# A change to a kernel

A Trainium2 kernel in Tile. Each change is traced through the code before it is run; then its result is given, and at the end why.

## The inputs

The reference program's inputs, by name, type and shape:

~~~text
x: float32 [4, 64, 128, 128]
L0_conv_fg_w1: float32 [16, 64]
L0_conv_fg_w2: float32 [64, 16]
L0_conv_q_w: float32 [64, 64]
L0_conv_q_b: float32 [64]
L0_conv_sr1_w: float32 [64, 64, 8, 8]
L0_conv_sr1_b: float32 [64]
L0_conv_ln1_g: float32 [64]
L0_conv_ln1_b: float32 [64]
L0_conv_kv1_w: float32 [64, 128]
L0_conv_kv1_b: float32 [128]
L0_conv_sr2_w: float32 [64, 64, 16, 16]
L0_conv_sr2_b: float32 [64]
L0_conv_ln2_g: float32 [64]
L0_conv_ln2_b: float32 [64]
L0_conv_kv2_w: float32 [64, 128]
L0_conv_kv2_b: float32 [128]
L0_conv_dw_w: float32 [64, 1, 3, 3]
L0_conv_proj_w: float32 [64, 64]
L0_conv_proj_b: float32 [64]
L1_conv_gn1_w: float32 [64]
L1_conv_gn1_b: float32 [64]
L1_conv_afno_w1: float32 [2, 4, 16, 16]
L1_conv_afno_b1: float32 [2, 4, 16]
L1_conv_afno_w2: float32 [2, 4, 16, 16]
L1_conv_afno_b2: float32 [2, 4, 16]
L1_conv_gn2_w: float32 [64]
L1_conv_gn2_b: float32 [64]
L1_conv_fe_w: float32 [64, 64]
L1_conv_fe_b: float32 [64]
L1_conv_g1_w: float32 [128, 64]
L1_conv_g1_b: float32 [128]
L1_conv_bn1_g: float32 [128]
L1_conv_bn1_b: float32 [128]
L1_conv_bn1_rm: float32 [128]
L1_conv_bn1_rv: float32 [128]
L1_conv_ca_w1: float32 [8, 128]
L1_conv_ca_b1: float32 [8]
L1_conv_ca_w2: float32 [128, 8]
L1_conv_ca_b2: float32 [128]
L1_conv_g2_w: float32 [64, 128]
L1_conv_g2_b: float32 [64]
L1_conv_bn2_g: float32 [64]
L1_conv_bn2_b: float32 [64]
L1_conv_bn2_rm: float32 [64]
L1_conv_bn2_rv: float32 [64]
L1_conv_g3_w: float32 [16, 64]
L1_conv_g3_b: float32 [16]
L1_conv_shared_w: float32 [2, 64, 64]
L1_conv_shared_b: float32 [2, 64]
L1_conv_expert_w: float32 [16, 64, 64]
L1_conv_expert_b: float32 [16, 64]
L2_conv_w1: float32 [64, 64, 20, 20]
L3_conv_spa_in_w: float32 [256, 64]
L3_conv_spa_conv_w: float32 [128, 1, 4]
L3_conv_spa_conv_b: float32 [128]
L3_conv_spa_xproj_w: float32 [36, 128]
L3_conv_spa_dt_w: float32 [128, 4]
L3_conv_spa_dt_b: float32 [128]
L3_conv_spa_A_log: float32 [128, 16]
L3_conv_spa_D: float32 [128]
L3_conv_spa_out_w: float32 [64, 128]
L3_conv_spe_in_w: float32 [32, 8]
L3_conv_spe_conv_w: float32 [16, 1, 4]
L3_conv_spe_conv_b: float32 [16]
L3_conv_spe_xproj_w: float32 [33, 16]
L3_conv_spe_dt_w: float32 [16, 1]
L3_conv_spe_dt_b: float32 [16]
L3_conv_spe_A_log: float32 [16, 16]
L3_conv_spe_D: float32 [16]
L3_conv_spe_out_w: float32 [8, 16]
L3_conv_spa_gn_w: float32 [64]
L3_conv_spa_gn_b: float32 [64]
L3_conv_spe_gn_w: float32 [64]
L3_conv_spe_gn_b: float32 [64]
L3_conv_att_w: float32 [2]
~~~

## The kernel

This version passes the check below. Parts that the changes do not touch are left out, as marked.

~~~python
from contextlib import ExitStack, contextmanager
import ml_dtypes
import numpy as np
import concourse.bass as bass
import concourse.tile as tile
from concourse import mybir
F32 = mybir.dt.float32
BF16 = mybir.dt.bfloat16
AF = mybir.ActivationFunctionType
ALU = mybir.AluOpType
AX = mybir.AxisListType
PSUM = bass.MemoryType.PSUM
DRAM = bass.MemoryType.DRAM
NB, C, N = 4, 64, 128
HW = N * N
NM = 20
KEYS = 320
NE, TOPK = 16, 4
NS = 16
KW = 65
ZC = 33
RUN = 60
CW = KW + 4
RZ = CW * N
CR = 7
# ... lines 26 to 29 left out
class Pack:
    def __init__(self):
        self.parts, self.at, self.n = [], {}, 0
    def add(self, name, a):
        a = np.asarray(a, np.float32)
        a = a.reshape(a.shape[0], -1) if a.ndim != 1 else a.reshape(-1, 1)
        self.at[name] = (a.shape[0], self.n, a.shape[1])
        self.parts.append(a)
        self.n += a.shape[1]
    def array(self):
        out = np.zeros((128, self.n), np.float32)
        for (rows, c0, w), a in zip(self.at.values(), self.parts):
            out[:rows, c0 : c0 + w] = a
        return out
def both(a):
    return np.concatenate([a, a], 0)
def blocks(a, n):
    out = np.zeros((n * a.shape[0], n * a.shape[1]), np.float32)
    for i in range(n):
        out[i * a.shape[0] : (i + 1) * a.shape[0], i * a.shape[1] : (i + 1) * a.shape[1]] = a
    return out
def spread(a, n):
    out = np.zeros((a.shape[0], n, a.shape[1], n), np.float32)
    for i in range(n):
        out[:, i, :, i] = a
    return out.reshape(a.shape[0] * n, a.shape[1] * n)
def head_cols(a):
    out = np.zeros(a.shape[:-1] + (4, 32), np.float32)
    out[..., :16] = a.reshape(a.shape[:-1] + (4, 16))
    return out.reshape(a.shape[:-1] + (128,))
def mode_order():
    out = []
    for t in range(4):
        one = [(2 * t + 1 + a, p) for a in range(2) for p in range(NM)]
        out.append(one + [((-q) % NM, (-p) % NM) for q, p in one] + [((0, 10, 9, 11)[t], p) for p in range(NM)])
    return out
def transform_tables():
    t = {}
    i = np.arange(N, dtype=np.float64)
    th = 2 * np.pi / N
    ang = lambda a, b: th * np.outer(a, b)
    ar, ai = np.arange(65), np.arange(1, 64)
    t["fh"] = np.concatenate([np.cos(ang(i, ar)), -np.sin(ang(i, ai))], 1)
# ... lines 73 to 81 stand in the diff
    t["hcos"], t["hsin"] = c32, s32
    by_32 = np.arange(N).reshape(2, 2, 32).transpose(1, 0, 2).reshape(N)
    t["zr"] = np.concatenate([c32.T, -s32.T], 0)[:, by_32]
    t["zi"] = np.concatenate([s32.T, c32.T], 0)[:, by_32]
    a32 = np.where(k32 == 0, 1.0, 2.0)[:, None] / N
    t["iw"] = np.concatenate([a32 * c32.T, -a32 * s32.T], 0)
    m = np.arange(NM)
    cm, sm = np.cos(ang(i, m)), np.sin(ang(i, m))
    t["wl2"] = np.concatenate([cm, sm], 1)
    f = th * (m[:, None] + m[None, :])
    al2, be2 = 1 - np.sin(f), np.cos(f)
    r1 = cm[:, None, :] * al2[None] - sm[:, None, :] * be2[None]
    r2 = -sm[:, None, :] * al2[None] - cm[:, None, :] * be2[None]
    neg = (-m) % NM
    for name, r in (("r1", r1), ("r2", r2)):
        t[name] = r
        t[name + "n"] = r[:, neg][:, :, neg]
    ker = np.exp(-0.5 * np.arange(-4, 5, dtype=np.float32) ** 2)
# ... lines 100 to 106 left out
    mask = (np.abs(np.fft.fftfreq(N)) <= 0.25).astype(np.float64)
    gs = blur(N)
    c1, s1 = np.cos(ang(i, m + 1)), np.sin(ang(i, m + 1))
    ht = [cm, -sm, -s1, -c1]
    wt = [cm, sm, c1, s1]
    g = np.stack([(gs @ a).T for a in ht], 1)
    wi = np.stack([((gs @ a) * mask[:, None]).T for a in wt], 0)
    t["gq"] = np.zeros((100, N, 32))
    t["wiq"] = np.zeros((4, 32, N))
    for quarter, rows in enumerate(mode_order()):
        for a in range(5):
            for i, (q, p) in enumerate(rows[20 * a : 20 * a + 20]):
                t["gq"][20 * a + i, :, a:20:5] = g[p].T
# ... lines 120 to 126 left out
    t["ident"] = np.eye(128)
    t["gm8"] = (c128[:, None] // 8 == c128[None] // 8) / 16.0
    last = CW * (N % CR)
# ... lines 130 to 134 left out
    share = np.where(np.arange(128) < 64, 1 - odd, odd)
    t["gme"] = np.stack([np.broadcast_to((c128[:, None] // 16 == b) * share[:, None] / 16.0, (128, 128)) for b in range(NB)], 1)
    t["goh"] = (c128[:, None] // 16 == np.arange(4)[None]).astype(np.float64)
    t["fold"] = (c128[:, None] == np.arange(C)[None]) / HW
    t["half"] = (c128[:, None] == np.arange(C)[None]) * 0.5
    p = np.arange(128)
    t["mine"] = p[:, None] // 64 + np.array([[0.0, 2.0]])
    e = np.arange(NE)
    t["lt"] = np.broadcast_to((e[None, :] < e[:, None]).reshape(1, -1), (128, NE * NE))
    t["sg"] = np.where((p[:, None] >= 64) & (p[None] < 64), -1.0, 1.0)
    i64 = np.eye(64)
    t["hsum"] = np.block([[i64, i64], [i64, -i64]])
    t["hneg"] = np.block([[-i64, i64], [i64, i64]])
    return t
def layouts(inp):
    tb = transform_tables()
    L0 = {k[8:]: np.asarray(v) for k, v in inp.items() if k.startswith("L0_conv_")}
    L1 = {k[8:]: np.asarray(v) for k, v in inp.items() if k.startswith("L1_conv_")}
# ... lines 153 to 162 stand in the diff
    a.add("projb", both(L0["proj_b"]))
    for i in ("1", "2"):
        a.add("kvk" + i, head_cols(L0[f"kv{i}_w"][:, :C]))
        a.add("kvv" + i, L0[f"kv{i}_w"][:, C:])
        kb = head_cols(L0[f"kv{i}_b"][:C]).reshape(4, 32).copy()
        kb[:, 16] = 4.0
        a.add("kb" + i, kb.reshape(128))
        a.add("vb" + i, L0[f"kv{i}_b"][C:])
        a.add("srb" + i, np.broadcast_to(L0[f"sr{i}_b"], (128, C)))
        a.add("lng" + i, L0[f"ln{i}_g"])
        a.add("lnb" + i, L0[f"ln{i}_b"])
    a.add("dw", L0["dw_w"].reshape(C, 9))
    sr1 = L0["sr1_w"].reshape(C, C, 8, 4, 2).transpose(4, 1, 2, 3, 0)
    out["sr1"] = np.ascontiguousarray(sr1.reshape(128, 32, C))
    sr2 = L0["sr2_w"].reshape(C, C, 16, 8, 2).transpose(4, 1, 2, 3, 0)
    out["sr2"] = np.ascontiguousarray(sr2.reshape(128, 128, C))
    for k in ("w1t", "hcos", "hsin", "zr", "zi", "iw", "gm8", "fold", "half", "mine", "lt", "sg", "wl2", "hsum", "hneg"):
        a.add(k, both(tb[k]) if k == "iw" else tb[k])
    for i in ("1", "2"):
        w, bb = L1["afno_w" + i], L1["afno_b" + i].reshape(2, C)
        wr, wi = (np.zeros((C, C), np.float32) for _ in range(2))
        for n in range(4):
            at = slice(16 * n, 16 * n + 16)
            wr[at, at], wi[at, at] = w[0, n], w[1, n]
        a.add("aw" + i, np.concatenate([np.concatenate([wr, wi], 1), np.concatenate([wi, wr], 1)], 0))
# ... lines 188 to 194 left out
    a.add("fe", blocks(L1["fe_w"].T, 2))
    a.add("sh", both(np.concatenate([L1["shared_w"][s].T for s in range(2)], 1)))
    a.add("shb", L1["shared_b"].reshape(128))
    a.add("ew", both(L1["expert_w"].transpose(2, 0, 1)))
    a.add("eb", both(L1["expert_b"].T))
    for k in ("g1_w", "ca_w1", "ca_w2", "g2_w", "g3_w"):
        a.add(k, L1[k].T)
# ... lines 202 to 207 left out
    for rows in mode_order():
        for q, p in rows[:40] + rows[80:]:
            mw.append(np.concatenate([w1[:, :, p, q], w1[:, :, (-p) % NM, (-q) % NM]], 0))
# ... lines 211 to 222 left out
    for name, n in (("spa", 1), ("spe", 8)):
        w = {k[4:]: v for k, v in L3.items() if k.startswith(name + "_")}
        di, r = w["dt_w"].shape
        rep = lambda v: np.repeat(v, n, axis=0)
        groups = lambda m: m if n == 1 else np.einsum("cd,gh->gcdh", m, eye).reshape(n * m.shape[0], n * m.shape[1])
        inw = w["in_w"].T
        d.add(name + "_in", both(groups(inw[:, :di])))
        d.add(name + "_z", both(groups(inw[:, di:])))
        cw = rep(w["conv_w"][:, 0]).T
        for j in range(2):
            rows = [np.broadcast_to(cw[2 * j + i], (64, 128)) for i in range(2)]
            d.add(f"{name}_c{j}", np.concatenate(rows, 0))
# ... lines 235 to 237 left out
        d.add(name + "_dt", spread(w["dt_w"].T, n))
# ... lines 239 to 241 left out
        al = rep(w["A_log"]).reshape(8, 16, 2, 8)
        d.add(name + "_al", al.transpose(1, 3, 0, 2).reshape(128, 16))
        d.add(name + "_d", rep(w["D"]))
        ow = w["out_w"].T
# ... lines 246 to 249 left out
    for k in ("gm16w", "gme", "goh", "ident"):
# ... lines 251 to 255 left out
class Net:
    def __init__(self, tc, aps, at, out):
        self.tc, self.nc, self.d, self.at, self.out = tc, tc.nc, aps, at, out
        self.turn = 0
        self.pair = False
    def ps(self, tag):
        if tag == "pt":
            self.pair = not self.pair
            tag = "s" if self.pair else "pt"
        if tag == "s":
            return self.ps_pair()[:, :512]
        return self.bank(tag)
    def ps_pair(self):
        return self.psum.tile([128, 1024], F32, tag="s", name="ps_s", bufs=self.psbufs["s"])
    def mm(self, out, lhsT, rhs, start=True, stop=True):
        self.nc.tensor.matmul(out, lhsT, rhs, start=start, stop=stop)
    def move(self, out, in_):
# ... lines 273 to 275 left out
        else:
            self.nc.scalar.copy(out, in_)
    def unpack(self, pool, which):
        name = "pack_" + which
        t = pool.tile(list(self.d[name].shape), F32, name=name)
# ... lines 281 to 285 left out
    def norm_affine(self, pool, mv, gm, w, b, eps, rows=128):
        nc = self.nc
        n = mv.shape[0]
# ... lines 289 to 299 left out
        nc.scalar.activation(sd, p2[:rows, 0:1], AF.Sqrt, bias=eps[:rows])
# ... lines 301 to 309 left out
    def layers_0_to_2(self, x2s, x2k):
        tc, nc = self.tc, self.nc
        with ExitStack() as ctx:
            const = ctx.enter_context(tc.tile_pool(name="const", bufs=1))
# ... lines 314 to 320 left out
            with tc.tile_pool(name="big", bufs=4) as big, tc.tile_pool(name="srw", bufs=1) as srw:
                self.big = big
# ... lines 323 to 325 left out
                for b in range(NB):
                    with self.banks(f"a{b}", s=2, pt=2, m=2):
                        xf = self.spectral_gate(b)
                        kT, va, hold = self.keys_values(b, xf)
                    with self.banks(f"b{b}", s=3, pt=3, o=1, m=1):
                        xc = self.attention(b, xf, kT, va)
                    hold.close()
                    with self.banks(f"c{b}", s=2, pt=2, m=2):
                        self.fourier_mixing(b, xc)
                        self.experts(b, xc)
                        self.hartley(b, xc)
            with self.banks("d", s=2, pt=2, m=2):
                self.hartley_back(x2s, x2k)
    @contextmanager
    def banks(self, name, **bufs):
        with self.tc.tile_pool(name="psum_" + name, bufs=1, space=PSUM) as self.psum:
            self.psbufs = bufs
            yield
    def bank(self, tag):
# ... lines 345 to 352 stand in the diff
            f"p ({' '.join(names)}) -> p {' '.join(names)}", **{n: s for n, s in zip(names[1:], shape[2:])}
        ) if len(shape) > 2 else t
    def spectral_gate(self, b):
        nc, k = self.nc, self.k
        xh = self.big_tile(128, C, N)
        src = self.d["x"][b].rearrange("c h w -> h c w")
        for i in range(2):
            nc.sync.dma_start(xh[:, 32 * i : 32 * i + 32, :], src[:, 32 * i : 32 * i + 32, :])
        A = self.big_tile(128, N, C)
        for c4 in range(0, C, 4):
            p = self.ps("pt")
# ... lines 364 to 450 stand in the diff
            p = self.ps("pt")
            for i in range(4):
                w = 2 * (w4 + i)
                self.mm(p[:, 128 * i : 128 * i + 128], Cw[:, w : w + 2, :].rearrange("s w c -> s (w c)"), k("ih"))
            src = p.rearrange("p (w a i) -> p i a w", w=4, a=8)
            for a in range(2):
                self.move(xf[:, 8 * a : 8 * a + 8, :, w4 : w4 + 4], src[:, 8 * a : 8 * a + 8])
        return xf
    def keys_values(self, b, xf):
        nc, k = self.nc, self.k
        xflat = xf.rearrange("p i a w -> p (i a w)")
        sr2 = self.big_tile(128, 128, C)
        nc.scalar.dma_start(sr2, self.d["sr2"])
        hold = ExitStack()
        kp = hold.enter_context(self.tc.tile_pool(name=f"kv{b}", bufs=1))
        xsT = kp.tile([64, KEYS], F32, name="xsT")
        def normed(p, rows, path, at):
            xs = kp.tile([128, C], F32, name="xs", bufs=2)[:rows]
            nc.vector.tensor_tensor(xs, p[:rows, :C], k("srb" + path)[:rows], ALU.add)
            st = kp.tile([128, 6], F32, name="lnst", bufs=2)[:rows]
            nc.vector.bn_stats(st, xs)
            mv = kp.tile([128, 2], F32, name="lnmv", bufs=2)[:rows]
            nc.vector.bn_aggr(mv, st)
            sd = kp.tile([128, 1], F32, name="lnsd", bufs=2)[:rows]
            nc.scalar.activation(sd, mv[:, 1:2], AF.Sqrt, bias=self.eps[:rows])
            nc.vector.reciprocal(sd, sd)
            nc.vector.tensor_scalar(xs, xs, mv[:, 0:1], sd, ALU.subtract, ALU.mult)
            pt = self.ps("m")
            nc.tensor.transpose(pt[:C, :rows], xs, k("ident")[:rows, :rows])
            nc.vector.tensor_scalar(
                xsT[:, at : at + rows], pt[:C, :rows], k("lng" + path), k("lnb" + path), ALU.mult, ALU.add
# ... lines 482 to 499 left out
        pk, pv = self.ps("s"), self.ps("pt")
        for i, (at, n) in enumerate(((0, 256), (256, 64))):
# ... lines 502 to 506 left out
        for par in range(2):
            src = pv[:64, 128 * par : 128 * par + 128].rearrange("p (a w) -> p a w", a=8)
            nc.vector.tensor_scalar(vp[0][:, 1 + par : 16 + par : 2, 1:17], src, k("vb1"), None, ALU.add)
        src = pv[:64, 256:320].rearrange("p (a w) -> p a w", a=8)
        nc.vector.tensor_scalar(vp[1][:, 1:9, 1:9], src, k("vb2"), None, ALU.add)
        for i, (v, par, step, wd, at) in enumerate(
            ((vp[0], 0, 2, 16, 0), (vp[0], 1, 2, 16, 128), (vp[1], 0, 1, 8, 256))
        ):
            o = vd[:, at : at + 8 * wd].rearrange("p (a w) -> p a w", a=8)
            for tap in range(9):
                dy, dx = divmod(tap, 3)
                win = v[:, dy + par : dy + par + 7 * step + 1 : step, dx : dx + wd]
# ... lines 519 to 524 left out
            pt = self.ps("m")
            self.mm(pt[:rows, :C], vd[:, at : at + rows], k("ident")[:C, :C])
            nc.vector.tensor_copy(va[:rows, i, :, 0:16], pt[:rows, :C].rearrange("p (h d) -> p h d", h=4))
        return kT, va, hold
    def attention(self, b, xf, kT, va):
        nc, k = self.nc, self.k
        xc = self.big_tile(128, 64, N)
# ... lines 532 to 534 left out
        ring = [self.big_tile(128, 16, 512) for _ in range(2)]
        with self.tc.tile_pool(name=f"at{b}", bufs=2) as ap:
            qs, us, os, ns = {}, {}, {}, {}
            def slot(n, i):
                return ring[n % 2][:, i, :]
            def queries(n):
                ps = []
                for m in (n, n + 1):
                    wp, i2 = m % 2, m // 2
                    half = slice(64 * wp, 64 * wp + 64)
                    ps.append(self.bank("om"[wp]))
                    self.mm(ps[-1], k("qw")[half], xflat[half, 512 * i2 : 512 * i2 + 512])
                for m, p in enumerate(ps):
                    qs[n + m] = ap.tile([128, 512], F32, name="qT", bufs=4)
                    nc.scalar.activation(qs[n + m], p, AF.Identity, bias=k("qb"))
            def maxima(n, j, pair):
                ps = []
                for h in (2 * pair, 2 * pair + 1):
                    hd = slice(32 * h, 32 * h + 32)
                    ps.append(self.bank("s"))
                    self.mm(ps[-1][:, :KEYS], qs[n][hd, 128 * j : 128 * j + 128], kT[hd, :KEYS])
                for i, p in enumerate(ps):
                    at = 64 * pair + 32 * i + 16
                    nc.vector.tensor_reduce(self.nmz[n % 2][:, j, at : at + 1], p[:, :KEYS], AX.X, ALU.max, negate=True)
            def lowered(n):
                p = self.ps("m")
                for j in range(4):
                    nc.tensor.transpose(p[:, 128 * j : 128 * j + 128], self.nmz[n % 2][:, j, :], k("ident"))
                us[n] = ap.tile([128, 512], F32, name="uT")
                nc.vector.tensor_tensor(us[n], p, qs.pop(n), ALU.add)
            def weights(n, i):
                kt, pair = divmod(i, 2)
                rows = slice(0, 128 if kt < 2 else 64)
                ps = []
                for h in (2 * pair, 2 * pair + 1):
                    hd = slice(32 * h, 32 * h + 32)
                    ps.append(self.bank("pt"))
                    self.mm(ps[-1], kT[hd, 128 * kt : 128 * kt + 128], us[n][hd, :])
                for q, p in enumerate(ps):
                    nc.scalar.activation(slot(n, 2 * i + q)[rows], p[rows], AF.Exp)
            def sums(n, kt):
                if kt == 0:
                    os[n] = self.bank("o")
                rows = slice(0, 128 if kt < 2 else 64)
                for h in range(4):
                    self.mm(
                        os[n][32 * h : 32 * h + 32, :],
                        va[rows, kt, h, :],
                        slot(n, 4 * kt + h)[rows],
# ... lines 584 to 586 left out
                if kt == 2:
                    del us[n]
                    o = ap.tile([128, 512], F32, name="o")
                    nc.scalar.copy(o, os.pop(n))
                    os[n] = o
            def divided(n):
                p = self.ps("m")
                o = os.pop(n)
                for j in range(4):
                    nc.tensor.transpose(p[:, 128 * j : 128 * j + 128], o[:, 128 * j : 128 * j + 128], k("ident"))
# ... lines 597 to 600 left out
                nc.vector.tensor_tensor(
                    ns[n], v[:, :, 0:16], r.unsqueeze(2).to_broadcast([128, 16, 16]), ALU.mult
                )
            def turned(n):
                p = self.ps("m")
                v = ns.pop(n).rearrange("p (j h) d -> p j (h d)", j=4)
                for j in range(4):
                    nc.tensor.transpose(p[:C, 128 * j : 128 * j + 128], v[:, j, :], k("ident"))
                ns[n] = ap.tile([C, 512], F32, name="nT")
                nc.scalar.copy(ns[n], p[:C])
# ... lines 611 to 621 left out
            for n in range(32):
                do = lambda when, f, *a, n=n: todo.append((6 * n + when, len(todo), f, (n, *a)))
# ... lines 624 to 631 left out
                for kt, when in enumerate((11.6, 14.6, 15.5)):
                    do(when, sums, kt)
                do(20.4, divided)
                do(25.4, turned)
                do(29.4, projected)
            E = mybir.EngineType
            with self.tc.manual_schedule(engines={E.PE, E.DVE, E.Activation}):
# ... lines 639 to 641 left out
    def turned(self, xc):
        T = self.big_tile(128, C, 2, 64)
        for h4 in range(0, 64, 4):
            p = self.ps("pt")
            for i in range(4):
                self.nc.tensor.transpose(p[:, 128 * i : 128 * i + 128], xc[:, h4 + i, :], self.k("ident"))
            self.move(
                T[:, :, :, h4 : h4 + 4].rearrange("w c a h -> w h a c"), p.rearrange("w (h a c) -> w h a c", h=4, a=2)
            )
        return T.rearrange("w c a h -> w c (a h)")
    def fourier_mixing(self, b, xc):
        nc, k = self.nc, self.k
        with self.tc.tile_pool(name=f"fm{b}", bufs=1) as fp, self.tc.tile_pool(name=f"fmw{b}", bufs=3) as fw:
            st = fp.tile([128, 16, 6], F32, name="st1")
            for i in range(16):
                nc.vector.bn_stats(st[:, i, :], xc[:, 4 * i : 4 * i + 4, :].rearrange("p h w -> p (h w)"))
            mv = fp.tile([128, 2], F32, name="mv1")
            nc.vector.bn_aggr(mv, st.rearrange("p i s -> p (i s)"))
            s1, t1 = self.norm_affine(fp, mv, k("gm8"), k("gn1_w"), k("gn1_b"), self.eps)
            T = self.turned(xc)
            U = self.big_tile(128, 32, 3, C)
            for c4 in range(0, C, 4):
                p = self.ps("pt")
                for i in range(4):
                    self.mm(p[:, 128 * i : 128 * i + 128], T[:, c4 + i, :], k("w1t", N))
                for t in range(3):
                    self.move(
                        U[:, :, t, c4 : c4 + 4].rearrange("h k c -> h c k"),
                        p.rearrange("h (c t k) -> h t c k", c=4, t=4)[:, t],
                    )
            X = fp.tile([128, 32, 32], F32, name="X")
            for k0 in (0, 16):
                p = self.ps("s")
                for t, tab in enumerate(("hcos", "hsin")):
                    for g in range(4):
                        at = slice(k0 + 4 * g, k0 + 4 * g + 4)
# ... lines 678 to 684 left out
                xk = fw.tile([128, 512], F32, name="xk", bufs=2)
                self.move(xk, p)
                p = self.ps("s")
                for i in range(4):
                    nc.tensor.transpose(p[:, 128 * i : 128 * i + 128], xk[:, 128 * i : 128 * i + 128], k("ident"))
# ... lines 690 to 698 left out
            aw = [fp.tile([128, 128], F32, name=f"aw{i}") for i in range(2)]
            for i in range(2):
                nc.gpsimd.tensor_tensor(aw[i], k(f"aw{i + 1}"), k("sg"), ALU.mult)
            o1 = fp.tile([128, 32, 32], F32, name="o1")
            for k0 in (0, 16):
                p = self.ps("s")
                self.mm(p, aw[0], X[:, k0 : k0 + 16, :].rearrange("p a b -> p (a b)"))
                nc.scalar.activation(
                    o1[:, k0 : k0 + 16, :].rearrange("p a b -> p (a b)"), p, AF.Gelu, bias=k("ab1")
                )
            o2 = fp.tile([64, 32, C], F32, name="o2")
            for k0 in range(0, 32, 8):
# ... lines 711 to 718 left out
                nc.vector.tensor_tensor(
                    o2[:, k0 : k0 + 8, :],
                    p[:64].rearrange("p (a c) -> p a c", a=8),
                    k("ab2").unsqueeze(1).to_broadcast([64, 8, C]),
                    ALU.add,
                )
            Z = self.big_tile(128, 32, 2, C)
            for c8 in range(0, C, 8):
                p = self.ps("pt")
                for i in range(8):
                    for h in range(2):
                        for r, tab in enumerate(("zr", "zi")):
# ... lines 731 to 736 left out
                src = p.rearrange("p (c a h) -> p a c h", c=8, a=2)
                for a in range(2):
                    self.move(Z[:, :, a, c8 : c8 + 8].rearrange("p h c -> p c h"), src[:, a])
            s1p = fp.tile([128, 1], F32, name="s1p")
            nc.vector.tensor_scalar(s1p, s1, 1.0, None, ALU.add)
            st2 = fp.tile([128, 16, 6], F32, name="st2")
            for i in range(8):
                ps = [self.ps("pt") for _ in range(2)]
                for j in range(4):
                    for h, p in enumerate(ps):
                        rows = slice(64 * h, 64 * h + 64)
# ... lines 748 to 752 left out
                for h, p in enumerate(ps):
                    h0 = 32 * h + 4 * i
                    at = xc[:, h0 : h0 + 4, :].rearrange("p h w -> p (h w)")
                    tmp = fw.tile([128, 512], F32, name="tmp")
                    nc.scalar.activation(tmp, at, AF.Identity, bias=t1, scale=s1p)
# ... lines 758 to 762 left out
    def gate_constants(self, const):
# ... lines 764 to 766 left out
        for i, (n, lin) in enumerate(((128, "g1_b"), (64, "g2_b"))):
            bn = f"bn{i + 1}_"
            sd = const.tile([n, 1], F32, name=bn + "sd")
            nc.scalar.activation(sd, k(bn + "rv"), AF.Sqrt, bias=self.eps[:n])
# ... lines 771 to 776 left out
            self.bn.append((s, t))
        self.wsel = [const.tile([128, 128], F32, name=f"wsel{i}") for i in range(2)]
    def experts(self, b, xc):
        nc, k = self.nc, self.k
        E = mybir.EngineType
        with self.tc.tile_pool(name=f"ex{b}", bufs=1) as ep, self.tc.tile_pool(name=f"exw{b}", bufs=3) as ew:
            feats = self.big_tile(128, 8192)
            ysh = [self.big_tile(128, 8, 1024) for _ in range(2)]
            gs = ep.tile([128, 16], F32, name="gs")
            px = lambda i: slice(512 * i, 512 * i + 512)
            piece = lambda i: xc[:, 4 * i : 4 * i + 4, :].rearrange("p h w -> p (h w)")
            acc = lambda i: ysh[i // 8][:, i % 8, :]
            def features(i):
                hn = ew.tile([128, 512], F32, name="hn")
                nc.vector.tensor_scalar(hn, piece(i), self.s2, self.t2, ALU.mult, ALU.add)
                p = self.bank("pt")
                self.mm(p, k("fe"), hn)
                nc.scalar.activation(feats[:, px(i)], p, AF.Gelu, bias=k("fe_b"), accum_out=gs[:, i : i + 1])
            def pair(i, w, bias, out):
                p = self.ps_pair()
                for a in range(2):
                    half = slice(64 * a, 64 * a + 64)
                    self.mm(p[:, 512 * a : 512 * a + 512], w[half], feats[half, px(i)])
                nc.scalar.activation(out, p, AF.Gelu, bias=bias)
            def shared(i):
                pair(i, k("sh"), k("shb"), acc(i))
            def column(lhsT, rhs, n):
                p = self.bank("m")
# ... lines 805 to 808 left out
            def chosen(i, p):
                y = ew.tile([128, 1024], F32, name="y")
                pair(i, self.wsel[p], eb[:, p : p + 1], y)
                nc.vector.scalar_tensor_tensor(acc(i), y, gate[:, p : p + 1], acc(i), ALU.mult, ALU.add)
            def added(i):
                p = self.bank("pt")
# ... lines 815 to 817 left out
            gf, h1, a1, sg, h2 = (tile_(n, m) for n, m in ((64, "gf"), (128, "h1"), (8, "a1"), (128, "sgm"), (64, "h2")))
            with self.tc.manual_schedule(engines={E.PE, E.DVE, E.Activation}):
# ... lines 820 to 826 left out
                nc.scalar.activation(h1, column(k("g1_w"), gf, 128), AF.Gelu, bias=self.bn[0][1], scale=self.bn[0][0])
                shared(2)
                nc.scalar.activation(a1, column(k("ca_w1"), h1, 8), AF.Gelu, bias=k("ca_b1"))
                shared(3)
                nc.scalar.activation(sg, column(k("ca_w2"), a1, 128), AF.Tanh, bias=k("ca_b2"))
                nc.vector.tensor_scalar(sg, sg, 0.5, 0.5, ALU.mult, ALU.add)
                nc.vector.tensor_tensor(h1, h1, sg, ALU.mult)
                shared(4)
                nc.scalar.activation(h2, column(k("g2_w"), h1, 64), AF.Gelu, bias=self.bn[1][1], scale=self.bn[1][0])
                shared(5)
                p = self.bank("m")
# ... lines 838 to 840 left out
                sj = sc.unsqueeze(1).to_broadcast([128, NE, NE])
                se = sc.unsqueeze(2).to_broadcast([128, NE, NE])
                gt, eq = (ep.tile([128, NE, NE], F32, name=m) for m in ("gtj", "eqj"))
                nc.vector.tensor_tensor(gt, sj, se, ALU.is_gt)
                nc.vector.tensor_tensor(eq, sj, se, ALU.is_equal)
                nc.vector.tensor_tensor(eq, eq, k("lt").rearrange("p (e j) -> p e j", e=NE), ALU.mult)
                nc.vector.tensor_tensor(gt, gt, eq, ALU.add)
                rank = tile_(128, "rank", NE)
                nc.vector.tensor_reduce(rank, gt, AX.X, ALU.add)
# ... lines 850 to 858 left out
                def select(i):
                    wt = ew.tile([128, C, NE], F32, name="wt", bufs=2)
                    nc.gpsimd.tensor_tensor(wt, wall, oh[:, i, :].unsqueeze(1).to_broadcast([128, C, NE]), ALU.mult)
                    at = slice(64 * (i % 2), 64 * (i % 2) + 64)
                    nc.vector.tensor_reduce(self.wsel[i // 2][:, at], wt, AX.X, ALU.add)
                def picked(name, src, n, by):
                    t = ep.tile([128, n, NE], F32, name=name + "t")
                    nc.vector.tensor_tensor(t, by, src.unsqueeze(1).to_broadcast([128, n, NE]), ALU.mult)
# ... lines 867 to 875 left out
                nc.scalar.activation(gate, gate, AF.Exp, scale=0.5)
                nc.scalar.activation(val, val, AF.Exp, scale=0.5)
# ... lines 878 to 892 left out
    def hartley(self, b, xc):
        nc, k = self.nc, self.k
        T = self.turned(xc)
        U = self.big_tile(128, 2 * NM, C)
        for c4 in range(0, C, 4):
            p = self.ps("pt")
# ... lines 899 to 904 left out
        with self.tc.tile_pool(name=f"ht{b}", bufs=1) as hp:
# ... lines 906 to 920 left out
    def hartley_back(self, x2s, x2k):
        tc, nc = self.tc, self.nc
        with tc.tile_pool(name="hb", bufs=1) as hp:
# ... lines 924 to 927 left out
            with tc.tile_pool(name="hw", bufs=4) as wp:
                for t, rows in enumerate(mode_order()):
# ... lines 930 to 941 left out
                    pairs = p[:64, :320].rearrange("o (i s b) -> o s b i", s=2, b=NB)
# ... lines 943 to 949 left out
            with tc.tile_pool(name="hs", bufs=3) as sp:
# ... lines 951 to 958 left out
                def over_q(h4):
                    dt = dts.pop(h4)
                    for bp in range(2):
                        if h4 % 8 == 0:
                            rows[bp] = (
                                sp.tile([128, 8, CW], F32, name=f"st{bp}"),
                                sp.tile([128, 8, KW], F32, name=f"sk{bp}"),
# ... lines 966 to 977 left out
                        if h4 % 8 == 4:
                            h0 = h4 - 4
# ... lines 980 to 986 left out
    def layer3(self, x2s, x2k, y1, ye):
        tc, nc = self.tc, self.nc
        self.x2s, self.x2k, self.y1, self.ye = x2s, x2k, y1, ye
        with ExitStack() as ctx:
            pool = lambda name, bufs: ctx.enter_context(tc.tile_pool(name=name, bufs=bufs))
            const = pool("c3", 1)
            self.psum = ctx.enter_context(tc.tile_pool(name="psum3", bufs=1, space=PSUM))
# ... lines 994 to 997 left out
            with tc.tile_pool(name="d3", bufs=1) as dp:
# ... lines 999 to 1020 left out
    def scan_constants(self, pool, k):
# ... lines 1022 to 1040 left out
        one = keep("one", (128, 1))
# ... lines 1042 to 1053 left out
            nc.vector.tensor_scalar(keep(key, (128, 128)), k("ident"), by, None, ALU.mult)
# ... lines 1055 to 1058 left out
    def spa_load(self, u):
        nc, n = self.nc, u["n"]
        A = self.work.tile([128, CR * CW + 2], F32, name="A0", bufs=3)
# ... lines 1062 to 1078 left out
    def spe_load(self, m, g):
        n = min(4 * CPX, GPX - 4 * CPX * m)
        A = self.A1[m % 2]
        b, half = divmod(g, 2)
        at = half * GPX + 4 * CPX * m
        src = self.image(self.x2k, b)[:, at : at + n].rearrange("(t c) x -> c t x", c=8)
        self.nc.sync.dma_start(A[8 * g : 8 * g + 8, 3:10, :n], src[:, 0:7])
        self.nc.sync.dma_start(A[64 + 8 * g : 72 + 8 * g, 2:10, :n], src)
    def spe_taps(self, u):
        A, x = self.A1[u["at"] // 4 % 2], self.spe_px(u["at"])[1]
# ... lines 1089 to 1092 left out
    def tile2(self, key, u, bufs=2):
# ... lines 1094 to 1108 left out
    def do_dt(self, u, part):
        nc, c, n = self.nc, u["c"], u["n"]
        one = lambda key: self.work.tile([128, 512], F32, name=key, bufs=1)[:, :n]
# ... lines 1112 to 1203 left out
        rows = slice(64 * (i % 2), 64 * (i % 2) + 64)
# ... lines 1205 to 1218 left out
    def spe_out(self, u):
# ... lines 1220 to 1223 left out
        rows = slice(64 * par, 64 * par + 64)
# ... lines 1225 to 1234 left out
        at = x % (2 * CPX)
        nc.scalar.copy(self.o1[rows, :, at : at + CPX], p.rearrange("p (x t) -> p t x", t=8))
        last = c == chunks - 1
# ... lines 1238 to 1254 left out
        for to, of in u.get("st", ()):
# ... lines 1256 to 1258 left out
    def scans(self, us):
# ... lines 1260 to 1317 left out
        E = mybir.EngineType
        with self.tc.manual_schedule(engines={E.PE, E.DVE, E.Activation, E.Pool}):
            for _, _, f, a in sorted(todo, key=lambda x: x[:2]):
                f(*a)
    def affine(self, b):
# ... lines 1323 to 1342 left out
        one = lambda name: sm.tile([128, 1], F32, name=name)
        s1, t1, m = one("s1"), one("t1"), one("m1")
        for of, to in ((rs, s1), (mean, m)):
# ... lines 1346 to 1359 left out
        ws, at, out = (CW, CW, KW, N), 0, []
# ... lines 1361 to 1364 left out
    def combine(self, b, i, part):
        nc, c3 = self.nc, self.c3
        R = 8
# ... lines 1368 to 1370 left out
        if part == 0:
            for hh in range(2):
                rows = slice(64 * hh, 64 * hh + 64)
                h0 = 64 * hh + R * i
# ... lines 1375 to 1381 left out
        elif part in (2, 4):
# ... lines 1383 to 1389 left out
        else:
# ... lines 1391 to 1393 left out
            for hh in range(2 if part == 5 else 0):
                h0 = 64 * hh + R * i
                nc.sync.dma_start(self.out[b, :, h0 : h0 + R, :], out[64 * hh : 64 * hh + 64])
    def run(self):
        with self.tc.tile_pool(name="dram", bufs=1, space=DRAM) as dp:
# ... lines 1399 to 1408 left out
    arrays, at = layouts({k: np.asarray(v) for k, v in inputs.items()})
# ... lines 1410 to 1420 left out
~~~

## The check

Each version is built for the chip and then run in the instruction-level simulator with its race detector on. The run must end, and the outputs must be finite and agree with the reference within bounds. A version can fail by a data race, a semaphore race, a deadlock, NaN or inf, wrong values, a read of memory that it has not written, or a refusal by the build. The simulator fills memory that was never written with NaN and refuses most reads of bytes that still belong to an earlier tile. Tile gives a tile its slot at its first write; tiles of one tag take their slots in the order in which the code first writes them, while other ready work may be reordered; a deadlock over slots is found when the kernel is built. The race detector takes semaphore waits and drains, with what follows from them, as order. Queue order serves between TensorE's matmuls and transposes, except in the row-tile case below; on another engine it does not order a compute instruction's write after an earlier compute instruction's read, whatever the distance. It also counts as data races, when nothing orders them, two engines on one PSUM bank and 32-partition quadrant, reads included; two matmuls from different row tiles of one tiling mode into one bank and quadrant; and two Pool instructions in which different Q7 cores both read or both write the same 16 partitions, the cores being counted from each operand's start partition. A wait on an engine's compute instruction covers its earlier compute instructions. Most reads of SBUF or PSUM bytes last written under another tensor's name are refused, padding included.

## Change 1, to the kernel above

~~~diff
--- before.py
+++ after.py
@@ -73,9 +73,9 @@
     cc, ss = np.cos(ang(i, i)), np.sin(ang(i, i))
     t["dre"] = np.concatenate([cc, -ss], 1) / N
     t["dim"] = np.concatenate([ss, cc], 1) / N
-    t["icos"], t["isin"] = cc / N, ss / N
     al = np.where((ar == 0) | (ar == 64), 1.0, 2.0)
-    t["ih"] = np.concatenate([al[:, None] * np.cos(ang(ar, i)), -2 * np.sin(ang(ai, i))], 0)
+    re, im = al[:, None] * np.cos(ang(ar, i)), -2 * np.sin(ang(ai, i))
+    t["ih"] = np.concatenate([re[:64], im, re[64:]], 0) / 2
     k32 = np.arange(32)
     c32, s32 = np.cos(ang(i, k32)), np.sin(ang(i, k32))
     t["w1t"] = np.concatenate([c32, -s32, -c32], 1) / N
@@ -153,10 +153,10 @@
     L3 = {k[8:]: np.asarray(v) for k, v in inp.items() if k.startswith("L3_conv_")}
     out = {"x": np.ascontiguousarray(inp["x"])}
     a = Pack()
-    for k in ("ident", "fh", "dre", "dim", "icos", "isin", "ih"):
+    for k in ("ident", "fh", "dre", "dim", "ih"):
         a.add(k, tb[k])
     a.add("fg1", blocks(L0["fg_w1"].T, 2))
-    a.add("fg2", blocks(L0["fg_w2"].T, 2))
+    a.add("fg2", np.tile(blocks(L0["fg_w2"].T, 2), (4, 1)))
     a.add("qw", both(head_cols(L0["q_w"])))
     a.add("qb", head_cols(L0["q_b"]))
     a.add("proj", L0["proj_w"])
@@ -345,8 +345,8 @@
         return self.psum.tile([128, 512], F32, tag=tag, name="ps_" + tag, bufs=self.psbufs[tag])
     def big_tile(self, *shape):
         size = int(np.prod(shape[1:]))
-        assert size <= 8192
-        t = self.big.tile([128, 8192], F32, tag="big", name="big")
+        assert size <= 8320
+        t = self.big.tile([128, 8320], F32, tag="big", name="big")
         t = t[: shape[0], :size]
         names = "abcd"[: len(shape) - 1]
         return t.rearrange(
@@ -364,87 +364,131 @@
             for i in range(4):
                 self.mm(p[:, 128 * i : 128 * i + 128], xh[:, c4 + i, :], k("fh"))
             self.move(A[:, :, c4 : c4 + 4].rearrange("w s c -> w c s"), p.rearrange("w (c s) -> w c s", c=4))
-        S1 = self.big_tile(128, C, N)
-        S2 = self.big_tile(128, C, N)
+        spec = self.big_tile(128, 32, 256)
         pairs = [(0, 64)] + [(2 * i - 1, 2 * i) for i in range(1, 32)] + [(63,)]
-        with self.tc.tile_pool(name=f"fft{b}", bufs=1) as fp, self.tc.tile_pool(name=f"ffw{b}", bufs=3) as fw:
-            for g0 in range(0, 33, 11):
-                grp = pairs[g0 : g0 + 11]
-                spec = fp.tile([128, 11, 256], F32, name="spec")
-                mag = fp.tile([128, 11, 128], F32, name="mag")
-                if g0 == 22:
-                    nc.vector.memset(spec[64:128, 10, :], 0.0)
-                for j0 in range(0, 11, 2):
-                    js = range(j0, min(j0 + 2, 11))
-                    p = self.ps("s")
-                    for j in js:
-                        at = p[:, 256 * (j - j0) : 256 * (j - j0) + 256]
-                        ks = grp[j]
-                        if ks == (0, 64):
-                            self.mm(at[0:64], A[:, 0, :], k("dre"))
-                            self.mm(at[64:128], A[:, 64, :], k("dre"))
-                        else:
-                            m = C * len(ks)
-                            re = A[:, ks[0] : ks[-1] + 1, :].rearrange("w s c -> w (s c)")
-                            im = A[:, 64 + ks[0] : 65 + ks[-1], :].rearrange("w s c -> w (s c)")
-                            self.mm(at[:m], re, k("dre"), stop=False)
-                            self.mm(at[:m], im, k("dim"), start=False)
-                    if g0 + j0 == 32:
-                        nc.scalar.copy(spec[0:64, 10, :], p[0:64, 0:256])
+        E = mybir.EngineType
+        with (
+            self.tc.tile_pool(name=f"fft{b}", bufs=1) as fp,
+            self.tc.tile_pool(name=f"ffw{b}", bufs=2) as fw,
+            self.tc.manual_schedule(engines={E.PE, E.DVE, E.Activation}),
+        ):
+            mag = self.big_tile(128, 33, 128)
+            nc.gpsimd.memset(mag[64:128, 32, :], 0.0)
+            last = fp.tile([64, 256], F32, name="last")
+            def spectrum(g):
+                p = self.ps("s")
+                for j, ks in enumerate(pairs[2 * g : 2 * g + 2]):
+                    at = p[:, 256 * j : 256 * j + 256]
+                    if ks == (0, 64):
+                        self.mm(at[0:64], A[:, 0, :], k("dre"))
+                        self.mm(at[64:128], A[:, 64, :], k("dre"))
                     else:
-                        w = 256 * len(js)
-                        nc.scalar.copy(spec[:, j0 : j0 + len(js), :].rearrange("p j f -> p (j f)"), p[:, :w])
-                    n = len(js)
-                    sq = fw.tile([128, 2, 256], F32, name="sq")
-                    sp = spec[:, j0 : j0 + n, :]
-                    nc.gpsimd.tensor_tensor(sq[:, :n], sp, sp, ALU.mult)
-                    nc.vector.tensor_tensor(mag[:, j0 : j0 + n, :], sq[:, :n, 0:128], sq[:, :n, 128:256], ALU.add)
-                mflat = mag.rearrange("p j f -> p (j f)")
-                nc.scalar.activation(mflat, mflat, AF.Sqrt)
-                hid = fp.tile([32, 11, 128], F32, name="hid")
-                for j0 in range(0, 11, 4):
-                    n = min(4, 11 - j0)
-                    p = self.ps("m")
-                    self.mm(p[:32, : 128 * n], k("fg1"), mflat[:, 128 * j0 : 128 * (j0 + n)])
-                    nc.scalar.activation(
-                        hid[:, j0 : j0 + n, :].rearrange("p j f -> p (j f)"), p[:32, : 128 * n], AF.Gelu
+                        m = C * len(ks)
+                        re = A[:, ks[0] : ks[-1] + 1, :].rearrange("w s c -> w (s c)")
+                        im = A[:, 64 + ks[0] : 65 + ks[-1], :].rearrange("w s c -> w (s c)")
+                        self.mm(at[:m], re, k("dre"), stop=False)
+                        self.mm(at[:m], im, k("dim"), start=False)
+                rows, n = (128, 2) if g < 16 else (64, 1)
+                sp = spec[:, 2 * g : 2 * g + 2, :] if g < 16 else last.unsqueeze(1)
+                nc.scalar.copy(sp.rearrange("p j f -> p (j f)"), p[:rows, : 256 * n])
+                sq = fw.tile([128, 2, 256], F32, name="sq")[:rows, :n]
+                nc.gpsimd.tensor_tensor(sq, sp, sp, ALU.mult)
+                nc.vector.tensor_tensor(mag[:rows, 2 * g : 2 * g + n, :], sq[:, :, 0:128], sq[:, :, 128:256], ALU.add)
+            def roots(j):
+                at = mag[:, 4 * j : 4 * j + 4, :].rearrange("p j f -> p (j f)")
+                nc.scalar.activation(at, at, AF.Sqrt)
+            def hidden(g):
+                p = self.bank("m")
+                if g == 2:
+                    self.mm(p[:32, :128], k("fg1"), mag[:, 32, :])
+                    return p
+                for q in range(4):
+                    at = mag[:, 16 * g + q : 16 * g + q + 13 : 4, :]
+                    self.mm(p[32 * q : 32 * q + 32].rearrange("p (i f) -> p i f", i=4), k("fg1"), at)
+                return p
+            def active(g, p):
+                rows, w = (128, 512) if g < 2 else (32, 128)
+                hid[g] = fw.tile([128, 512], F32, name="hid", bufs=3)
+                nc.scalar.activation(hid[g][:rows, :w], p[:rows, :w], AF.Gelu)
+            def turned(g):
+                p = self.ps("pt")
+                for j in range(2 if g < 16 else 1):
+                    for i in range(2):
+                        at = 256 * i + 128 * j
+                        src = spec[:, 2 * g + j] if g < 16 else last
+                        rows = src.shape[0]
+                        nc.tensor.transpose(
+                            p[:, at : at + rows], src[:, 128 * i : 128 * i + 128], k("ident")[:rows, :rows]
+                        )
+                return p
+            def gates(j):
+                p = self.bank("m")
+                n = 4 if j < 8 else 1
+                for q in range(n):
+                    rows = slice(32 * q, 32 * q + 32)
+                    self.mm(
+                        p[:, 128 * q : 128 * q + 128],
+                        hid[j // 4][rows, 128 * (j % 4) : 128 * (j % 4) + 128],
+                        k("fg2")[rows],
                     )
-                for j0 in range(0, 11, 2):
-                    js = range(j0, min(j0 + 2, 11))
-                    n = len(js)
-                    p = self.ps("m")
-                    for j in js:
-                        self.mm(p[:, 128 * (j - j0) : 128 * (j - j0) + 128], hid[:, j, :], k("fg2"))
-                    gt = fw.tile([128, 2, 128], F32, name="gt")
-                    gflat = gt.rearrange("p j f -> p (j f)")[:, : 128 * n]
-                    nc.scalar.activation(gflat, p[:, : 128 * n], AF.Sigmoid)
-                    nc.gpsimd.tensor_scalar(gflat, gflat, 1.0, 1.0, ALU.mult, ALU.add)
-                    pt = self.ps("pt")
-                    for j in js:
-                        for i in range(2):
-                            o = 256 * (j - j0) + 128 * i
-                            nc.tensor.transpose(pt[:, o : o + 128], spec[:, j, 128 * i : 128 * i + 128], k("ident"))
-                    for j in js:
-                        ks = grp[j]
-                        nk = len(ks)
-                        o = 256 * (j - j0)
-                        gv = gt[:, j - j0, : C * nk].rearrange("w (k c) -> w k c", k=nk)
-                        re = pt[:, o : o + C * nk].rearrange("w (k c) -> w k c", k=nk)
-                        im = pt[:, o + 128 : o + 128 + C * nk].rearrange("w (k c) -> w k c", k=nk)
-                        step = 64 if ks == (0, 64) else 1
-                        slot = lambda S, at: S[:, :, at : at + step * (nk - 1) + 1 : step].rearrange("w c k -> w k c")
-                        nc.vector.tensor_tensor(slot(S1, ks[0]), re, gv, ALU.mult)
-                        nc.vector.scalar_tensor_tensor(slot(S2, ks[0]), im, -1.0, gv, ALU.mult, ALU.mult)
-                        if step == 1:
-                            nc.vector.tensor_tensor(slot(S1, 64 + ks[0]), im, gv, ALU.mult)
-                            nc.gpsimd.tensor_copy(slot(S2, 64 + ks[0]), slot(S1, ks[0]))
+                gt = fw.tile([128, 512], F32, name="gt")
+                nc.scalar.activation(gt[:, : 128 * n], p[:, : 128 * n], AF.Tanh, scale=0.5)
+                return gt
+            def gated(g, p, gt, S):
+                v = p.rearrange("w (i r c) -> w i r c", i=2, r=4)
+                def put(rows, at):
+                    n = rows.stop - rows.start
+                    gv = gt[:, 64 * rows.start : 64 * rows.stop].rearrange("w (r c) -> w r c", r=n)
+                    for i in range(2):
+                        out = S[:, :, 65 * i + at : 65 * i + at + n].rearrange("w c r -> w r c")
+                        nc.vector.scalar_tensor_tensor(out, gv, 3.0, v[:, i, rows], ALU.add, ALU.mult)
+                if g == 0:
+                    put(slice(0, 1), 0)
+                    put(slice(2, 4), 1)
+                    one = fw.tile([128, C], F32, name="one", bufs=1)
+                    nc.vector.tensor_scalar(one, gt[:, 64:128], 3.0, None, ALU.add)
+                    nc.vector.tensor_tensor(S[:, :, 129], one, v[:, 0, 1], ALU.mult)
+                    nc.vector.scalar_tensor_tensor(S[:, :, 64], one, -1.0, v[:, 1, 1], ALU.mult, ALU.mult)
+                elif g < 16:
+                    put(slice(0, 4), 4 * g - 1)
+                else:
+                    put(slice(0, 1), 63)
+            hid = {}
+            S = self.big_tile(128, C, 130)
+            for g in range(17):
+                spectrum(g)
+                if g % 2 and g > 2:
+                    roots((g - 3) // 2)
+            roots(7)
+            at = mag[:, 32, :]
+            nc.scalar.activation(at, at, AF.Sqrt)
+            h0 = hidden(0)
+            ps = [turned(0)]
+            active(0, h0)
+            ps.append(turned(1))
+            h1 = hidden(1)
+            active(1, h1)
+            for j in range(9):
+                gt = gates(j)
+                if j == 0:
+                    active(2, hidden(2))
+                for g in (2 * j, 2 * j + 1):
+                    if g > 16:
+                        continue
+                    if g > 1:
+                        ps.append(turned(g))
+                    gated(g, ps[g], gt[:, 256 * (g % 2) : 256 * (g % 2) + 256], S)
         Cw = self.big_tile(128, N, C)
+        cos, sin, minus = k("dre")[:, :N], k("dim")[:, :N], k("dre")[:, N:]
         for c4 in range(0, C, 4):
             p = self.ps("pt")
             for i in range(4):
                 at = p[:, 128 * i : 128 * i + 128]
-                self.mm(at, S1[:, c4 + i, :], k("icos"), stop=False)
-                self.mm(at, S2[:, c4 + i, :], k("isin"), start=False)
+                s = S[:, c4 + i, :]
+                self.mm(at[0:64], s[:, 0:64], cos, stop=False)
+                self.mm(at[64:128], s[:, 66:130], cos, stop=False)
+                self.mm(at[0:64], s[:, 65:129], minus, start=False)
+                self.mm(at[64:128], s[:, 1:65], sin, start=False)
             self.move(Cw[:, :, c4 : c4 + 4].rearrange("s w c -> s c w"), p.rearrange("s (c w) -> s c w", c=4))
         xf = self.big_tile(128, 16, 8, 64)
         for w4 in range(0, 64, 4):
~~~

### Trace

1. Hunks in order.
- Tables: `icos` and `isin` are dropped. The `ih` rows become re[0:64], im (63 rows), re[64], all halved.
- Pack: `fg2` is tiled four times along the rows, from [32,128] to [128,128].
- `big_tile`: the slot grows from 8192 to 8320 fp32 columns, with tag "big" and bufs=4.
- `spectral_gate` body: `S1` and `S2` go. `spec`, `mag` and `S` become big tiles. `last`, `sq`, `hid` (bufs 3), `gt` and `one` are new. The code runs under `manual_schedule` for PE, DVE and ACT. PSUM tags "s", "pt" and "m" are used. `gates` issues four matmuls with operands on `rows = slice(32 * q, 32 * q + 32)`.
- Inverse over w: four matmuls per channel into `at[0:64]` and `at[64:128]`.

2. Space. Each big slot grows by 128 × 4 = 512 B, so four slots add 2 KiB per partition. The pack loses 256 columns (1 KiB), and `fg2` keeps its 128 columns. The constant pools are left out, so no total can be formed. Sizes against the limit: `spec` 8192, `mag` 33 × 128 = 4224, `S` 64 × 130 = 8320. All meet `size <= 8320`.

3. Big slots: can four hold the live tiles?
- First writes come in the order `xh`, `A`, then `spec` and `mag`, then `S`, then `Cw`.
- `xh` is released after the `fh` matmuls, so `A`, `spec` and `mag` take three slots.
- `S` is first written in `gated(0)`, after the last read of `A` in `spectrum(16)`.
- `Cw` is written when only `S` is still needed.
- The first write of `mag` is a Pool memset placed after the code for `A`. For b > 0 it needs a slot from the previous image's tiles, whose readers come earlier in the code and do not depend on it.

No cycle shows in the printed lines.

4. `spectrum` and `roots`, coverage.
- g = 0..15 writes `spec[:, 2g:2g+2]` and `mag[:, 2g:2g+2]` on 128 rows.
- g = 16 has the single pair (63,), with m = 64. It reads `A[:, 63]` and `A[:, 127]` and fills `last` and `mag[:64, 32]`. The memset fills `mag[64:128, 32]`.
- `roots` runs at g = 3, 5, ..., 15 with j = 0..6, and `roots(7)` follows. At g = 3 it reads columns 0..3 (written by g = 0, 1). At g = 15, j = 6 reads columns 24..27. `roots(7)` reads 28..31, and column 32 has its own Sqrt.
- Each column is rooted once, after it is written.
- The Pool instructions touch SBUF only and start at partition 0, except the memset, which starts at 64. Counted from its start partition, that memset uses cores 0..3 for partitions 64..127 of `mag`. No other Pool instruction writes `mag`.

5. `hidden` and `active`.
- For g = 0, q selects `mag` columns q, q+4, q+8, q+12, since the slice stop q+13 admits q+12. The output goes to partitions 32q..32q+31 of one "m" bank.
- The operands `k("fg1")` and `mag` span all 128 partitions from 0, so these are column tiles of one row tile, in different quadrants. The Trainium skill, page "PSUM — Partial Sum Buffer", allows column tiles to share a bank on disjoint partitions.
- `hid[g]` row block q, column block i holds pair 16g + 4i + q.
- `gates(j)` reads `hid[j // 4]` block q at column j % 4, which is pair 4j + q. That matches g = 2j and 2j+1.
- `hid[2]` is written on `[:32, :128]` and read at j = 8, q = 0 on exactly that range.

6. PSUM slots under the manual order. `ps("pt")` alternates between tags "s" and "pt", with two slots each.
- `turned(0)` and `turned(1)` take one slot of each tag and are read at j = 0. Later `turned(g)` is followed at once by `gated(g)`.
- On tag "m": h0 is read by `active(0)`, h1 by `active(1)`, `gates(0)` by its Tanh, and then `hidden(2)` follows. No more than two are open.
- `hid` holds three tiles in three slots.

No deadlock arises here.

7. `gates(j)`: do the four matmuls share a row tile?
- `p = self.bank("m")` is one [128,512] fp32 tile, which is one 2 KiB bank.
- At j = 0, q = 0 the operands are `hid[0][0:32, 0:128]` and `k("fg2")[0:32]`, and the output is `p[:, 0:128]`.
- At q = 1 both operands start at partition 32 and the output is `p[:, 128:256]`. At q = 2 and 3 they start at 64 and 96.
- The Trainium skill, page "TensorE: Matmul & The Clock Gate", states that the row tile follows the start partition of the operands. These are therefore row tiles 0, 32, 64 and 96, each with K = 32 and M = 128, in one tiling mode.
- Every output covers all 128 partitions, so all four matmuls write all four quadrants of the same bank, differing only in columns.

8. What orders them? No instruction of another engine stands between q = 0 and q = 1. The Tanh comes only after the loop. Two TensorE writes into one tile get queue order only, and the check does not accept queue order across row tiles. It counts two matmuls from different row tiles of one mode into one bank and quadrant as a data race. By contrast, `maxima` and `weights` call `self.bank(...)` once per head, so each row tile there has its own bank. In the old code `hid` had 32 partitions from 0, a single row tile. The conflict arises at b = 0, j = 0, between q = 0 and q = 1, on every schedule, and repeats for j = 1..7. At j = 8, n = 1, so there is no conflict.

9. `gated`, values and coverage.
- sigmoid(x) + 1 = (tanh(x/2) + 3) / 2. The code uses `Tanh, scale=0.5` and adds 3.0, and `ih` carries the `/ 2`.
- In `turned`, column 256i + 128j gives i = re/im and r = 2j + k.
- At g = 0, r = 0 is k = 0, going to columns 0 and 65. r = 2, 3 are k = 1, 2. r = 1 is k = 64, with re going to column 129 and −im to column 64.
- g = 1 puts k = 3..6 at 3, g = 15 puts k = 59..62, and g = 16 puts k = 63 at columns 63 and 128.
- All 130 columns of `S` are written. Each DVE instruction has one PSUM input.

10. Inverse.
- `at[0:64]` = re·cos − im·sin for k = 0..63, using `minus` = −ss/N.
- `at[64:128]` = columns 66..129 times cos plus columns 1..64 times sin. For k = 1..63 that is im·cos + re·sin. The last row is re64·cos − im64·sin, which matches the new `ih` order.
- The two open groups lie in quadrants 0-1 and 2-3, so the second start does not clear the first group's bits. Later i clear the bits only after the earlier groups are complete.

This part is consistent.

11. Weighing. Values, coverage and slot counts close. SBUF growth is about 1 KiB net in the big pool and pack, and its total cannot be formed. The one fault shown by printed lines is in `gates`: four row tiles write one "m" bank with only queue order between them, certain from the first image at j = 0. The forecast is a data race, a PSUM bank conflict between matmuls from different row tiles.

Verdict before the run: it fails with a data race (chance of passing: 10 in 100).

### Result

The version failed with a data race.

~~~text
PsumBankConflict: PSUM bank conflict (core 0): PE WRITE(ps_m_407) and the earlier PE WRITE(ps_m_407) both use PSUM bank 6, partitions 0-31, and nothing orders them: the earlier instruction is PE instruction #147 and engine PE is only synchronized with PE instructions through #134. PSUM collision: two Tensor Engine matmuls from different row tiles (stationary operands at SBUF partitions 0 and 32, tiling mode 32x128) write the same PSUM bank quadrant (partitions 0-127 and 0-127) without ordering. The PE array runs different row tiles of one tiling mode concurrently; on trn2 this is NRT error 1004 (PSUM_COLLISION) at 4 or more fp32 columns per matmul and silently wrong sums at 1-2 columns.
Prior Instruction I-408 :  PE Matmult wait:S[Activation_49]>=37 out=[dt.float32@ps_m_407_set:[[512, 128], [1, 128]]] in=[dt.float32@pack_a_72_set+928:[[5256, 32], [1, 128]], dt.float32@hid_393_set:[[512, 32], [1, 128]]] start_tensor_calc=True stop_tensor_calc=True tile_size=(32, 128) tile_position=(0, 0) 
Current Instruction I-409 :  PE Matmult out=[dt.float32@ps_m_407_set+128:[[512, 128], [1, 128]]] in=[dt.float32@pack_a_72_set+169120:[[5256, 32], [1, 128]], dt.float32@hid_393_set+16384:[[512, 32], [1, 128]]] start_tensor_calc=True stop_tensor_calc=True tile_size=(32, 128) tile_position=(32, 0) 
~~~

## Trying a fix

Steps 7 and 8 found this fault: I-408 and I-409 are the q = 0 and q = 1 matmuls of `gates(0)`, stationary `hid` at partitions 0 and 32, both writing `ps_m_407` in bank 6. A block-diagonal `fg2` lets one matmul supply all four column blocks.

~~~diff
--- before.py
+++ after.py
@@ -376,4 +376,9 @@
             nc.gpsimd.memset(mag[64:128, 32, :], 0.0)
             last = fp.tile([64, 256], F32, name="last")
+            fg2 = fp.tile([128, 512], F32, name="fg2")
+            nc.vector.memset(fg2, 0.0)
+            for q in range(4):
+                rows = slice(32 * q, 32 * q + 32)
+                nc.vector.tensor_copy(fg2[rows, 128 * q : 128 * q + 128], k("fg2")[rows])
             def spectrum(g):
                 p = self.ps("s")
@@ -425,11 +430,9 @@
                 p = self.bank("m")
                 n = 4 if j < 8 else 1
-                for q in range(n):
-                    rows = slice(32 * q, 32 * q + 32)
-                    self.mm(
-                        p[:, 128 * q : 128 * q + 128],
-                        hid[j // 4][rows, 128 * (j % 4) : 128 * (j % 4) + 128],
-                        k("fg2")[rows],
-                    )
+                self.mm(
+                    p[:, : 128 * n],
+                    hid[j // 4][: 32 * n, 128 * (j % 4) : 128 * (j % 4) + 128],
+                    fg2[: 32 * n, : 128 * n],
+                )
                 gt = fw.tile([128, 512], F32, name="gt")
                 nc.scalar.activation(gt[:, : 128 * n], p[:, : 128 * n], AF.Tanh, scale=0.5)
~~~

Each `gates(j)` now writes its bank with one matmul, so no two row tiles meet. The zero blocks keep the four pairs apart, and j = 8 reads only the 32 written rows. The new tile adds 2 KiB to the `fft` pool, whose pair of pools still totals under the 31 KiB of the old code. The remaining risk is a fault later in the run that the first race hid, or the larger `big` slots at a tighter stage. Chance of passing: 83 in 100.

The patched version passed the check.

The run confirms that one matmul with a block-diagonal `fg2` ends the conflict and that the outputs stay within bounds; the patched version was not run on a chip. The patch cures the fault without adding order between row tiles. It gives up the four K = 32 row tiles in `gates`, replaces them with one K = 128 matmul over zero blocks, and rebuilds the table for each image. `hid` stays packed.

## Why change 1 failed

The deciding rule comes from the check: two matmuls from different row tiles of one tiling mode may not write one bank and quadrant unordered. The Trainium skill, page "PSUM — Partial Sum Buffer", states the same: the collision error appears from 4 fp32 columns per matmul, and these write 128, so the chip would raise that error too. In the passing kernel every `fg2` matmul read `hid[:, j, :]` from partition 0, one row tile.

The trace in hindsight. Steps 7 and 8 decided it: row tiles 0, 32, 64 and 96 write one "m" bank with queue order only. Step 1 is wrong to call `sq`, `hid` and `gt` new: the removed lines already had tiles under these names. Step 9 is wrong that each DVE instruction has one PSUM input: the `tensor_scalar` into `one` reads `gt` in SBUF alone, so the true claim is at most one. Neither slip bears on the fault. Step 2 rested on left-out pools and formed no total, and step 3's claim on the previous image's slots rested partly on left-out lines. The failing version was built, which settles its space and the slot questions of steps 3 and 6. Its run stopped before the outputs were compared; the patched version ran to the end with outputs within bounds, and its patch leaves the lines behind steps 4 and 10 as they were. Those values therefore hold, and no second fault stood behind the first.

To carry over. When a change packs small-K matmuls by starting their operands at different partitions, such as 0, 32, 64 and 96 for K = 32, list the PSUM bank and quadrants of each output. Different row tiles of one tiling mode need different banks, different quadrants of one bank or an explicit order; disjoint columns of one bank and quadrant do not separate them. Where none of these is at hand, a block-diagonal operand can turn the row tiles into one matmul.
